# A change to a kernel

A Trainium2 kernel in raw Bass. Each change is traced through the code before it is run; then its result is given, and at the end why.

## The inputs

From the reference program:

~~~python
kernel_name = 'mk_lm_tower_d1_tok_ids512_r4_755688'
~~~

The reference program's inputs, by name, type and shape:

~~~text
x: int32 [32, 512]
L0_tok_pos_table: float32 [512, 128]
L0_tok_nest_table: float32 [16, 128]
L0_tok_seg_table: float32 [8, 128]
L0_tok_W: float32 [384, 128]
L0_attn_qkv_w: float32 [384, 128]
L0_attn_qkv_b: float32 [384]
L0_attn_out_w: float32 [128, 128]
L0_attn_out_b: float32 [128]
L0_ffn_gate_w: float32 [4, 128]
L0_ffn_thr_w: float32 [1, 128]
L0_ffn_fc1_w: float32 [4, 128, 128]
L0_ffn_lora_A: float32 [4, 128, 16]
L0_ffn_lora_B: float32 [4, 16, 128]
L0_ffn_fc2_w: float32 [4, 128, 128]
~~~

## The kernel

This version passes the check below. Parts that the changes do not touch are left out, as marked.

~~~python
from contextlib import ExitStack
import concourse.bass as bass
from concourse import mybir
ALU = mybir.AluOpType
ACT = mybir.ActivationFunctionType
AX = mybir.AxisListType
F32 = mybir.dt.float32
BF16 = mybir.dt.bfloat16
I32 = mybir.dt.int32
P = 128
NSEQ, S = 32, 512
NT = S // P
NH, HC = 8, 16
NE, NR = 4, 16
Q = 32
NNEST, NSEG = 16, 8
SEGROW = 64
HOT = 96
STK = 6 * HC
KROWS = STK + 3 * NH
SLOTS = 16
WREP = 1
TILES = NH * NT
MSTART = 8
RING, MIX = 3, 4
U = 4
HB, H2 = 5, 2
PE_ORDER = [("max", 0), ("scores", 0), ("product", 0), ("scores", 1), ("max", 1), ("values", 0)]
PRODUCTS = [
    ("project", -2), ("embed", 4), ("fc1_3", -3), ("low", -3), ("none", None), ("xn2T", -2), ("out", -3), ("gates", -2),
    ("turn_gates", -2), ("q", 4), ("fc1_0", -2), ("mT", 1), ("fc1_1", -2), ("k", 4), ("fc1_2", -2), ("v", 4),
]
BESIDE = (3, 7, 11)
ACT_WORK = [
    (1, 2, "qk", 3, 0), (2, 2, "relu", -3, 3), (3, 1, "qk", 3, 1), (4, 0, "ctx", -1, 1), (5, 2, "xn2T", -2, 0),
    (8, 0, "gates", -2, 0), (9, 0, "gate_exp", -2, 0), (10, 1, "relu", -2, 0),
    (12, 0, "mT", 1, 0), (12, 0, "ctx", 0, 0), (12, 1, "wT", -2, 0), (12, 1, "rT", 4, 0), (13, 0, "relu", -2, 1),
    (14, 1, "relu", -2, 2), (15, 2, "v", 4, 0),
]
DVE_WORK = [
    (0, 1, "add_attention", -2, 0), (1, 0, "stats2", -2, 0), (1, 1, "stats2", -2, 1), (2, 0, "moments2", -2, 0),
    (2, 1, "add_pos", 4, 0), (3, 0, "stats1", 4, 0), (3, 1, "stats1", 4, 1), (4, 0, "weigh", -3, 0),
    (5, 0, "moments1", 4, 0), (6, 1, "finish", -3, 0), (7, 1, "invert_den", -1, 0),
    (8, 1, "gate", -2, 0), (9, 1, "gate", -2, 1), (10, 0, "gate", -2, 2), (10, 0, "gate", -2, 3),
    (10, 1, "add_qk", 4, 0), (14, 0, "add_qk", 4, 1), (15, 2, "hot", 5, 0),
]
POOL_WORK = [
    ("scale", 3, 0), ("add_bias", 3, 0), ("scale", 3, 1), ("rstd2", -2, 0), ("norm2", -2, 0),
    ("second", 3, 0), ("residual", 3, 0), ("third", 3, 0), ("rstd1", 4, 0),
    ("second", 3, 1), ("residual", 3, 1), ("third", 3, 1), ("normalise", -1, 0), ("v", 3, 0),
]
SP_WORK = [
    ("ids", 5, 0), ("piece", 3, (0, 0)), ("piece", 3, (1, 0)), ("den_out", -1, 1), ("piece", 3, (0, 1)), ("den_in", -1, 0),
    ("piece", 3, (0, 2)), ("out", -3, 0), ("piece", 3, (1, 1)), ("rden_out", -1, 0), ("piece", 3, (1, 2)),
    ("rden_in", -1, 0), ("den_out", 0, 0), ("max_in", 1, 0), ("weights_out", -2, 0), ("rstd_out", 4, 0),
    ("weights_in", -2, 0), ("rstd_in", 4, 0), ("stack", 3, 0), ("stack", 3, 1),
]
EPS = 1e-5
QSCALE = HC ** -0.5
STACK = [(0, 0, 3), (3 * HC, 1, 2), (5 * HC, 2, 1)]
def tower(nc, x, posT, catT, consts, ident, tokW, qkvT, qkb, bv, ob, woT, wo_q, gateT, fc1T, loA, loBT, fc2T, out):
    ids_dram = nc.dram_tensor("ids_dram", (NSEQ, 2, S), BF16, kind="Internal").ap()
    stack_dram = nc.dram_tensor("stack_dram", (2, HC, 3, NH, S), BF16, kind="Internal").ap()
    den_dram = nc.dram_tensor("den_dram", (NH, S), F32, kind="Internal").ap()
    rden_dram = nc.dram_tensor("rden_dram", (2, 4, 2, S), F32, kind="Internal").ap()
    rstd_dram = nc.dram_tensor("rstd_dram", (NT, P), F32, kind="Internal").ap()
    w_dram = nc.dram_tensor("w_dram", (NE, WREP, S), F32, kind="Internal").ap()
    with ExitStack() as ctx:
        def sb(name, shape, dt=F32):
            return ctx.enter_context(nc.sbuf_tensor(name, shape, dt))
        def sem(name):
            return ctx.enter_context(nc.semaphore(name))
        sc = ctx.enter_context(nc.psum_tensor("sc", [P, RING, S], F32))
        pv = ctx.enter_context(nc.psum_tensor("pv", [P, S], F32))
        mix = ctx.enter_context(nc.psum_tensor("mix", [P, MIX, S], F32))
        def aux(name, n=NT):
            bank = mix[:, (3 * [p for p, _ in PRODUCTS].index(name) + 1) % MIX]
            return bank if n == 1 else bank.rearrange("p (j n) -> p j n", j=n)
        def max_bank(m):
            return mix[:, (3 * ((MSTART + m // 2) % SLOTS) + 2 * (m % 2)) % MIX]
        probs = sb("probs", [P, 8, 2, S])
        posT_sb = probs[:, 6, 0, :]
        fc2T_sb = probs[:, 6, 1, :].rearrange("p (e n) -> p e n", e=NE)
        catT_sb = sb("catT_sb", [P, HOT])
        const_sb = sb("const_sb", [P, 4 + NH])
        id32 = sb("id32", [P, P])
        id16 = sb("id16", [P, P], BF16)
# ... lines 88 to 99 left out
        exp_w = sb("exp_w", [P, P])
        posW = sb("posW", [P, NT, P])
        obias = sb("obias", [P, P])
# ... lines 103 to 107 left out
        after = sb("after", [P, 1])
# ... lines 109 to 120 left out
        rstd1 = sb("rstd1", [P, 2, NT])
# ... lines 122 to 128 left out
        kstk = sb("kstk", [P, U, NH, S], BF16)
# ... lines 130 to 132 left out
        mT = sb("mT", [3 * NH, S], BF16)
# ... lines 134 to 160 left out
        wT, rT = turned[0:NT * NE, :], turned[Q:Q + NT, :]
# ... lines 162 to 173 left out
        s_heads = sem("s_heads")
        s_set = sem("s_set")
        s_setmm = sem("s_setmm")
        s_setcp = sem("s_setcp")
# ... lines 178 to 181 left out
        s_const = sem("s_const")
# ... lines 183 to 188 left out
        s_rTmm, s_rT = sem("s_rTmm"), sem("s_rT")
        s_centre, s_foldmm, s_fold, s_fold2mm, s_pos = (sem(n) for n in ("s_centre", "s_foldmm", "s_fold", "s_fold2mm", "s_pos"))
# ... lines 191 to 197 left out
        s_stk = [sem(f"s_stk{a}") for a in "qk"]
        s_mxmm, s_max = sem("s_mxmm"), sem("s_max")
        s_mp = sem("s_mp")
        s_mTmm, s_mT, s_mrow = sem("s_mTmm"), sem("s_mT"), sem("s_mrow")
# ... lines 202 to 218 left out
        def upto(eng, s, b, per=1, k=None):
            k = per if k is None else k
            if isinstance(b, int):
                value = min(per * b + k, per * NSEQ)
                if value > 0:
                    eng.wait_ge(s, value)
            else:
                eng.wait_ge(s, b * per + k)
        def ring_free(eng, s, b, i):
            upto(eng, s, b, TILES, i - RING + 1 if i >= RING else min(i - 1, 0))
        def runs(b):
            return not isinstance(b, int) or 0 <= b < NSEQ
        def steps(eng, step):
            for t in range(-5, NSEQ + 3):
                step(t, t % U)
        block = ctx.enter_context(nc.Block())
        @block.sync
        def _(sp):
            sp.dma_start(xi, x).then_inc(s_x, 16)
            for dst, src in [(posT_sb, posT), (tokW_sb[:], tokW), (catT_sb[:], catT), (const_sb[:], consts), (id32[:], ident)]:
                sp.dma_start(dst, src).then_inc(s_emb_w, 16)
            sp.wait_ge(s_idset, 2)
# ... lines 241 to 243 left out
            sp.wait_ge(s_idsout, 16)
            sp.wait_ge(s_zrow, 32)
            def load_ids(b):
                upto(sp, s_hot, b - 1)
                sp.dma_start(ids_b[0:SEGROW, :], ids_dram[b, 0].partition_broadcast(SEGROW)).then_inc(s_ids, 16)
                sp.dma_start(ids_b[SEGROW:HOT, :], ids_dram[b, 1].partition_broadcast(HOT - SEGROW)).then_inc(s_ids, 16)
            def store_piece(b, side, p):
                upto(sp, (s_pc0, s_pc1, s_pc2)[p], b, 2, side + 1)
                if p == 0:
                    upto(sp, s_stk[side], b - 1, 48)
                sp.dma_start(stack_dram[side, :, p].rearrange("c h s -> h c s"),
                             pieces[:, side, p, :]).then_inc(s_pcout[side], 16)
            def load_qstack(b, u):
                upto(sp, s_pcout[0], b, 48)
                upto(sp, s_score, b - U, TILES)
                for row, p, n in STACK:
                    sp.dma_start(qstk[row:row + n * HC, u, :, :],
                                 stack_dram[0, :, p].unsqueeze(1).broadcast_to([HC, n, NH, S])).then_inc(s_stk[0], 16)
            def load_kstack(b, u):
                upto(sp, s_pcout[1], b, 48)
                upto(sp, s_score, b - U, TILES)
                for row, _, n in STACK:
                    sp.dma_start(kstk[row:row + n * HC, u, :, :], stack_dram[1, :, 0:n]).then_inc(s_stk[1], 16)
            def store_den(b, g, u):
                upto(sp, s_ctx, b, 2, g + 1)
                upto(sp, s_denin, b - 1, 16)
                row = (HC, 0)[g]
                sp.dma_start(den_dram[4 * g:4 * g + 4], ctx_sb[row:P:Q, u % 2, g, :]).then_inc(s_denout, 16)
            def store_weights(b):
                upto(sp, s_wT, b)
                upto(sp, s_win, b - 1, 16)
                for r in range(WREP):
                    sp.dma_start(w_dram[:, r].rearrange("e (j n) -> j e n", n=P), wT).then_inc(s_wout, 16)
            def load_max(b, u):
                upto(sp, s_mT, b)
                sp.dma_start(qstk[STK:KROWS, u, :, :],
                             mT[:].unsqueeze(1).broadcast_to([3 * NH, NH, S])).then_inc(s_mrow, 16)
            def load_den(b):
                upto(sp, s_denout, b, 32)
                upto(sp, s_rden, b - 1)
                sp.dma_start(den[:], den_dram.rearrange("h (k s) -> (h k) s", s=Q)).then_inc(s_denin, 16)
            def store_rden(b):
                for g in range(2):
                    upto(sp, s_rdin[g], b - 1, 16)
                upto(sp, s_rden, b)
                for g in range(2):
                    sp.dma_start(rden_dram[g, :, g].rearrange("q (k s) -> q k s", s=Q),
                                 rden[64 * g:64 * g + 64, :]).then_inc(s_rdout, 16)
# ... lines 292 to 299 left out
            def store_rstd(b):
                upto(sp, s_rT, b)
                upto(sp, s_rstdin, b - 1, 16)
                sp.dma_start(rstd_dram, rT).then_inc(s_rstdout, 16)
            def load_rstd(b):
                upto(sp, s_scaled, b - 1, 2)
                upto(sp, s_rstdout, b, 16)
                sp.dma_start(rstdb[:], rstd_dram.rearrange("j p -> (j p)").partition_broadcast(P)).then_inc(s_rstdin, 16)
            def load_weights(b):
                upto(sp, s_low, b - 1)
                upto(sp, s_wout, b, 16 * WREP)
                sp.dma_start(wrow[:], w_dram.rearrange("e r s -> (e r) s").unsqueeze(1).broadcast_to([NE * WREP, Q // WREP, S])
                             ).then_inc(s_win, 16)
            def store_out(b):
                upto(sp, s_out, b)
                sp.dma_start(out[b].rearrange("(j p) d -> p j d", p=P), out_sb[:]).then_inc(s_store, 16)
            work = {
                "ids": lambda b, u, _: load_ids(b),
                "piece": lambda b, u, part: store_piece(b, *part),
                "stack": lambda b, u, side: (load_qstack, load_kstack)[side](b, u),
                "den_in": lambda b, u, _: load_den(b),
                "rden_out": lambda b, u, _: store_rden(b),
                "rden_in": lambda b, u, _: load_rden(b),
                "weights_in": lambda b, u, _: load_weights(b),
                "max_in": lambda b, u, _: load_max(b, u),
                "den_out": lambda b, u, g: store_den(b, g, u),
                "weights_out": lambda b, u, _: store_weights(b),
                "out": lambda b, u, _: store_out(b),
                "rstd_out": lambda b, u, _: store_rstd(b),
                "rstd_in": lambda b, u, _: load_rstd(b),
            }
            def step(t, u):
                for name, ahead, part in SP_WORK:
                    if runs(t + ahead):
                        work[name](t + ahead, (u + ahead) % U, part)
            nc.disable_value_cache = True
            steps(sp, step)
            nc.disable_value_cache = False
            sp.wait_ge(s_store, 16 * NSEQ)
        @block.gpsimd
        def _(pool):
            for v in range(U):
                pool.memset(vals[:, v, :, 0:4, HC:Q], 1.0).then_inc(s_pconst, 1)
                pool.memset(vals[:, v, :, 4:NH, 0:HC], 1.0).then_inc(s_pconst, 1)
            def rstd(b, mv, ve, rs, s_mv, s_ve, s_rs):
                upto(pool, s_mv, b, NT)
                pool.tensor_tensor(ve[:], mv[:, :, 1], eps_sb[:], ALU.add).then_inc(s_ve, 1)
                upto(pool, s_ve, b)
                pool.tensor_tensor(rs, ve[:], minus_half[:], ALU.pow).then_inc(s_rs, 1)
            def rstd_first(b):
                upto(pool, s_v, b - 2, 2)
                upto(pool, s_rTmm, b - 2)
                rstd(b, mv1, ve1, rstd1[:, b % 2], s_mv1, s_ve1, s_rstd1)
            def rstd_second(b):
                upto(pool, s_xn2, b - 1)
                rstd(b, mv2, ve2, rstd2[:], s_mv2, s_ve2, s_rstd2)
            def add_bias(b, u):
                upto(pool, s_h, b)
                upto(pool, s_h2, b - HB)
                pool.tensor_tensor(hb_sb[:, b % HB], h_sb[:], obias[:].unsqueeze(1).broadcast_to([P, NT, P]),
                                   ALU.add).then_inc(s_hb, 1)
            def residual(b, side):
                upto(pool, s_pc0, b, 2, side + 1)
                pool.tensor_tensor(qkr[:, side, :], qk32[:, side, :], pieces[:, side, 0, :],
                                   ALU.subtract).then_inc(s_res0, 1)
            def second(b, side):
                upto(pool, s_pc0, b, 2, side + 1)
                upto(pool, s_pcout[side], b - 1, 48)
                pool.tensor_tensor(pieces[:, side, 1, :], qk32[:, side, :], pieces[:, side, 0, :],
                                   ALU.subtract).then_inc(s_pc1, 1)
            def norm2(b, u):
                upto(pool, s_mv2, b, NT)
                upto(pool, s_xn2Tmm, b - 1)
                pool.tensor_tensor(xn2[:], h2[:, b % H2], mv2[:, :, 0:1].broadcast_to([P, NT, P]),
                                   ALU.subtract).then_inc(s_hc2, 1)
                upto(pool, s_rstd2, b)
                upto(pool, s_hc2, b)
                pool.tensor_tensor(xn2[:], xn2[:], rstd2[:].unsqueeze(2).broadcast_to([P, NT, P]),
                                   ALU.mult).then_inc(s_xn2, 1)
            def third(b, side):
                upto(pool, s_pc1, b, 2, side + 1)
                upto(pool, s_res0, b, 2, side + 1)
                upto(pool, s_pcout[side], b - 1, 48)
                pool.tensor_tensor(pieces[:, side, 2, :], qkr[:, side, :], pieces[:, side, 1, :],
                                   ALU.subtract).then_inc(s_pc2, 1)
            def scale(b, side):
                upto(pool, s_rstdin, b, 16)
                upto(pool, s_raw, b, 2, side + 1)
                pool.tensor_tensor(qk32[:, side, :], qk32[:, side, :], rstdb[:], ALU.mult).then_inc(s_scaled, 1)
            def value(b, u):
                upto(pool, s_v32, b)
                pool.tensor_tensor(v32[:], v32[:], posV[:].rearrange("p j (h c) -> p j h c", h=NH),
                                   ALU.add).then_inc(s_vpos, 1)
                upto(pool, s_vpos, b)
                upto(pool, s_rstd1, b)
                upto(pool, s_pv, b - U, 8)
                for g, col in ((0, 0), (1, HC)):
                    pool.tensor_tensor(vals[:, u, :, 4 * g:4 * g + 4, col:col + HC], v32[:, :, 4 * g:4 * g + 4],
                                       rstd1[:, b % 2].unsqueeze(2).unsqueeze(3).broadcast_to([P, NT, 4, HC]),
                                       ALU.mult).then_inc(s_v, 1)
            def normalise(b, u):
                for g in range(2):
                    upto(pool, s_rdin[g], b, 16)
                    pool.tensor_tensor(ctxh[:, g, :], ctx_sb[:, u % 2, g, :], rdenb[:, g, :],
                                       ALU.mult).then_inc(s_ctxh, 1)
                upto(pool, s_ctxh, b, 2)
                upto(pool, s_projmm, b - 1)
                pool.tensor_tensor(ctxn[:], ctxh[:, 0, :], ctxh[:, 1, :], ALU.add).then_inc(s_ctxn, 1)
            pool.wait_ge(s_setcp, 4)
            pool.wait_ge(s_const, 3)
            pool.wait_ge(s_pos, 3)
            work = {
                "rstd1": lambda b, u, _: rstd_first(b),
                "rstd2": lambda b, u, _: rstd_second(b),
                "scale": lambda b, u, side: scale(b, side),
                "v": lambda b, u, _: value(b, u),
                "residual": lambda b, u, side: residual(b, side),
                "second": lambda b, u, side: second(b, side),
                "third": lambda b, u, side: third(b, side),
                "norm2": lambda b, u, _: norm2(b, u),
                "add_bias": lambda b, u, _: add_bias(b, u),
                "normalise": lambda b, u, _: normalise(b, u),
            }
            def step(t, u):
                for name, ahead, part in POOL_WORK:
                    if runs(t + ahead):
                        work[name](t + ahead, (u + ahead) % U, part)
            steps(pool, step)
        @block.scalar
        def _(act):
            weights = [(qkvT_sb, qkvT), (loBT_sb[:], loBT), (fc2T_sb, fc2T), (bv_sb[:], bv), (ob_sb[:], ob), (woT_sb[:], woT),
                       (qkb_sb[:], qkb), (wo_q_sb[:], wo_q), (gateT_sb[:], gateT),
                       (fc1T_sb[:], fc1T), (loA_sb[:], loA)]
            for dst, src in weights:
# ... lines 434 to 437 left out
            act.wait_ge(s_foldmm, 1)
            act.copy(posWT, sc[:, 0]).then_inc(s_fold, 1)
            act.wait_ge(s_foldmm, 2)
            act.copy(catWT, sc[:, 1, 0:HOT]).then_inc(s_fold, 1)
            act.wait_ge(s_foldmm, 3)
            act.mul(qkvC[:, 0], sc[:, 2, 0:P], QSCALE).then_inc(s_fold, 1)
            act.copy(qkvC[:, 1:3], sc[:, 2, P:3 * P].rearrange("p (i n) -> p i n", i=2)).then_inc(s_fold, 1)
            for side in range(2):
                act.wait_ge(s_fold2mm, 2 + side)
                act.copy(posQK[:, side, :], sc[:, 1 + side]).then_inc(s_pos, 1)
            act.wait_ge(s_fold2mm, 4)
            act.copy(posV[:], pv[:].rearrange("p (j n) -> p j n", j=NT)).then_inc(s_pos, 1)
            act.copy(kstk[STK:KROWS, 0, :, :],
                     const_sb[STK:KROWS, 4:4 + NH].unsqueeze(2).broadcast_to([3 * NH, NH, S])).then_inc(s_const, 1)
            act.wait_ge(s_const, 4)
            for u in range(1, U):
                act.dma_start(kstk[STK:KROWS, u, :, :], kstk[STK:KROWS, 0, :, :]).then_inc(s_heads, 16)
            def exp(b, i):
                c = i // 2
                upto(act, s_score, b, TILES, i + 1)
                if i % 8 == 0:
                    upto(act, s_pv, b, 8, 2 * (c // 4) - 2)
                act.activation(probs[:, c % 8, i % 2], sc[:, i % RING], ACT.Exp).then_inc(s_exp, 1)
            def copy_qk(b, side):
                upto(act, s_scaled, b, 2, side + 1)
                act.activation(qk32[:, side, :], qk32[:, side, :], ACT.Identity,
                               bias=(qb_sb[:], qkb_sb[:, 1:2])[side]).then_inc(s_qk32, 1)
                upto(act, s_qk32, b, 2, side + 1)
                upto(act, s_pcout[side], b - 1, 48)
                act.copy(pieces[:, side, 0, :], qk32[:, side, :]).then_inc(s_pc0, 1)
            def copy_v(b):
                upto(act, s_vmm, b)
                upto(act, s_v, b - 1, 2)
                act.copy(v32[:], aux("v", 1).rearrange("p (j h c) -> p j h c", j=NT, h=NH)).then_inc(s_v32, 1)
            def copy_mT(b):
                upto(act, s_mTmm, b)
                upto(act, s_mrow, b - 1, 16)
                act.copy(mT[:], aux("mT", 1)[0:3 * NH]).then_inc(s_mT, 1)
            def copy_ctx(b, g, u):
                upto(act, s_pv, b, 8, 4 * g + 4)
                upto(act, s_ctxh, b - 2, 2, g + 1)
                upto(act, s_denout, b - 2, 32)
                act.copy(ctx_sb[:, u % 2, g, :], pv[:]).then_inc(s_ctx, 1)
            def copy_xn2T(b):
                upto(act, s_xn2Tmm, b)
                upto(act, s_fc1mm, b - 1, NE)
                act.copy(xn2T[:], aux("xn2T", 1)).then_inc(s_xn2T, 1)
            def copy_gates(b):
                upto(act, s_gatmm, b)
                upto(act, s_turnmm, b - 1)
                act.copy(gat[:], aux("gates", 1)[:, 0:P]).then_inc(s_gat, 1)
            def gate_exp(b):
                upto(act, s_gate, b, 13, 3)
                upto(act, s_gate, b - 1, 13, 7)
                act.activation(lexp[:], lsub[:], ACT.Exp).then_inc(s_gexp, 1)
            def copy_wT(b):
                upto(act, s_wTmm, b)
                upto(act, s_wout, b - 1, 16 * WREP)
                act.copy(wT, aux("mT", 1)[Q:Q + NT * NE, 0:P]).then_inc(s_wT, 1)
            def copy_rT(b):
                upto(act, s_rTmm, b)
                upto(act, s_rstdout, b - 1, 16)
                act.copy(rT, aux("mT", 1)[2 * Q:2 * Q + NT, 0:P]).then_inc(s_rT, 1)
            def relu(b, e):
                upto(act, s_fc1mm, b, NE, e + 1)
                upto(act, s_lomm, b - 1)
                act.activation(hid[:, e, :], aux(f"fc1_{e}", 1), ACT.Relu).then_inc(s_hid, 1)
            work = {
                "qk": lambda b, u, side: copy_qk(b, side),
                "v": lambda b, u, _: copy_v(b),
                "xn2T": lambda b, u, _: copy_xn2T(b),
                "relu": lambda b, u, e: relu(b, e),
                "wT": lambda b, u, _: copy_wT(b),
                "rT": lambda b, u, _: copy_rT(b),
                "mT": lambda b, u, _: copy_mT(b),
                "ctx": lambda b, u, g: copy_ctx(b, g, u),
                "gates": lambda b, u, _: copy_gates(b),
                "gate_exp": lambda b, u, _: gate_exp(b),
            }
            def step(t, u):
                for c in range(SLOTS):
                    for place in range(3):
                        for name, ahead, part in [w[2:] for w in ACT_WORK if w[:2] == (c, place)]:
                            if runs(t + ahead):
                                work[name](t + ahead, (u + ahead) % U, part)
                        if place < 2 and runs(t):
                            exp(t, 2 * c + place)
            steps(act, step)
        @block.tensor
        def _(pe):
            pe.wait_ge(s_emb_w, 16 * 5)
            for j in range(NT):
                mm = pe.matmul(mix[:, 0, j * P:(j + 1) * P], posT_sb[:, j * P:(j + 1) * P], tokW_sb[:, 0, :], start=True, stop=True)
            mm.then_inc(s_setmm, 1)
            pe.matmul(mix[0:SEGROW, 1, 0:P], catT_sb[:, 0:SEGROW], tokW_sb[:, 1, :], start=True, stop=True)
            pe.matmul(mix[SEGROW:HOT, 1, 0:P], catT_sb[:, SEGROW:HOT], tokW_sb[:, 2, :], start=True, stop=True).then_inc(s_setmm, 1)
            pe.matmul(sc[:, 0], tokW_sb[:, 0, :], posT_sb, start=True, stop=True).then_inc(s_foldmm, 1)
            pe.matmul(sc[:, 1, 0:SEGROW], tokW_sb[:, 1, :], catT_sb[:, 0:SEGROW], start=True, stop=True)
# ... lines 536 to 538 left out
            pe.matmul(sc[:, 2, 0:3 * P], centre, qkvT_sb.rearrange("p i n -> p (i n)"), start=True, stop=True).then_inc(s_foldmm, 1)
            for e in range(NE):
                mm = pe.matmul(mix[Q * e:Q * e + Q, 2, 0:P], loBT_sb[:, e, :], fc2T_sb[:, e, :], start=True, stop=True)
            mm.then_inc(s_setmm, 1)
            pe.matmul(pv[:, 0:P], bv_sb[:].broadcast_to([P, P]), woT_sb[:], start=True, stop=False)
            pe.wait_ge(s_const, 1)
            pe.matmul(pv[:, 0:P], ones_sb[:], ob_sb[:], start=False, stop=True).then_inc(s_setmm, 1)
            pe.wait_ge(s_fold, 4)
            pe.matmul(sc[0:HOT, 0, 0:3 * P], catWT, qkvC.rearrange("p i n -> p (i n)"), start=True, stop=True).then_inc(s_fold2mm, 1)
            pe.wait_ge(s_setcp, 4)
            pe.wait_ge(s_table, 1)
            pe.wait_ge(s_pconst, 2 * U)
            pe.wait_ge(s_const, 3)
            def fold_positions():
                for side in range(2):
                    pe.matmul(sc[:, 1 + side], qkvC[:, side], posWT, start=True, stop=True).then_inc(s_fold2mm, 1)
                for j in range(NT):
                    mm = pe.matmul(pv[:, j * P:(j + 1) * P], posWT[:, j * P:(j + 1) * P], qkvC[:, 2], start=True, stop=True)
                mm.then_inc(s_fold2mm, 1)
            def scores_T(b, i, u):
                c, g = i // 2, i // 16
                half, h = c // 4 % 2, 4 * g + c % 4
                j = 2 * half + i % 2
                if i == 0:
                    upto(pe, s_mrow, b, 16)
                if i == 0 and isinstance(b, int) and b == 0:
                    pe.wait_ge(s_const, 4)
                    pe.wait_ge(s_heads, 16 * (U - 1))
                    pe.wait_ge(s_setcp, 5)
                    pe.wait_ge(s_pos, 3)
                ring_free(pe, s_exp, b, i)
                pe.matmul(sc[:, i % RING, :], kstk[0:KROWS, u, h, j * P:(j + 1) * P],
                          qstk[0:KROWS, u, h, :], start=True, stop=True).then_inc(s_score, 1)
            def values(b, r, jj, u):
                g, half = r // 2, r % 2
                if r == 0 and jj == 0:
                    upto(pe, s_v, b, 2)
                if jj == 0:
# ... lines 577 to 584 left out
            def scores(b, m, u):
# ... lines 586 to 589 left out
                pe.matmul(max_bank(m), qstk[0:STK, u, h, j * P:(j + 1) * P],
                          kstk[0:STK, u, h, :], start=True, stop=True).then_inc(s_mxmm, 1)
            def embed(b):
                upto(pe, s_hot, b)
                for j in range(NT):
                    mm = pe.matmul(aux("embed")[:, j, :], onehot[:, j * P:(j + 1) * P], table[:, 0], start=True, stop=True)
                mm.then_inc(s_embmm, 1)
            def turn(b, name, src, ready, n_ready, signal):
                upto(pe, ready, b, n_ready)
                for j in range(NT):
                    mm = pe.transpose(aux(name)[:, j, :], src[:, j, :], id32[:])
                mm.then_inc(signal, 1)
            def qk(b, side):
                upto(pe, s_hot, b)
                if b == 0:
                    pe.wait_ge(s_table, 2)
                pe.matmul(aux("qk"[side], 1), table[:, 1 + side], onehot[:], start=True, stop=True).then_inc((s_qmm, s_kmm)[side], 1)
            def v(b):
                upto(pe, s_hot, b)
                for j in range(NT):
                    mm = pe.matmul(aux("v")[:, j, :], onehot[:, j * P:(j + 1) * P], table[:, 3], start=True, stop=True)
                mm.then_inc(s_vmm, 1)
            def turn_max(b):
                upto(pe, s_mp, b, 4)
                for j in range(NT):
                    mm = pe.matmul(aux("mT")[0:3 * NH, j, :], mpc[:, j].rearrange("p a h -> p (a h)"), id16[:],
                                   start=True, stop=True)
                mm.then_inc(s_mTmm, 1)
            def project(b):
                upto(pe, s_ctxn, b)
                for j in range(NT):
                    mm = pe.matmul(aux("project")[:, j, :], ctxn[:, j * P:(j + 1) * P], wo_q_sb[:], start=True, stop=True)
                mm.then_inc(s_projmm, 1)
            def gates(b):
                upto(pe, s_xn2T, b)
                for j in range(NT):
                    mm = pe.matmul(aux("gates", 1)[Q * j:Q * j + Q, 0:P], gateT_sb[:], xn2T[:, j * P:(j + 1) * P],
                                   start=True, stop=True)
                mm.then_inc(s_gatmm, 1)
            def turn_gates(b):
                upto(pe, s_gat, b)
                pe.transpose(aux("turn_gates", 1)[:, 0:P], gat[:], id32[:]).then_inc(s_turnmm, 1)
            def fc1(b, e):
                upto(pe, s_xn2T, b)
                pe.matmul(aux(f"fc1_{e}", 1), fc1T_sb[:, e, :], xn2T[:], start=True, stop=True).then_inc(s_fc1mm, 1)
            def low_rank(b):
                upto(pe, s_hid, b, NE)
                for e in range(NE):
                    mm = pe.matmul(aux("low", 1)[Q * e:Q * e + Q], loA_sb[:, e, :], hid[:, e, :], start=True, stop=True)
                mm.then_inc(s_lomm, 1)
            def turn_weights(b):
                upto(pe, s_gate, b, 13)
                pe.matmul(aux("mT", 1)[Q:2 * Q, 0:P], wts[:].rearrange("p j e -> p (j e)"), id32[:],
                          start=True, stop=True).then_inc(s_wTmm, 1)
            def turn_rstd(b):
                upto(pe, s_rstd1, b)
                pe.matmul(aux("mT", 1)[2 * Q:2 * Q + NT, 0:P], rstd1[:, b % 2], id32[:],
                          start=True, stop=True).then_inc(s_rTmm, 1)
            def experts_out(b):
                upto(pe, s_low, b)
                for j in range(NT):
                    mm = pe.matmul(aux("out")[:, j, :], low[:, j * P:(j + 1) * P], exp_w[:], start=True, stop=True)
                mm.then_inc(s_outmm, 1)
            products = {
# ... lines 654 to 656 left out
                "xn2T": (lambda b: turn(b, "xn2T", xn2, s_xn2, 1, s_xn2Tmm), (s_xn2T, 1, 1)),
                "gates": (gates, (s_gat, 1, 1)),
                "turn_gates": (turn_gates, (s_gate, 13, 3)),
                "fc1_0": (lambda b: fc1(b, 0), (s_hid, NE, 1)),
                "fc1_1": (lambda b: fc1(b, 1), (s_hid, NE, 2)),
                "fc1_2": (lambda b: fc1(b, 2), (s_hid, NE, 3)),
                "fc1_3": (lambda b: fc1(b, 3), (s_hid, NE, 4)),
                "embed": (embed, (s_h, 1, 1)),
                "low": (low_rank, (s_low, 1, 1)),
                "mT": (turn_max, (s_mT, 1, 1)),
                "project": (project, (s_h2, 1, 1)),
                "out": (experts_out, (s_out, 1, 1)),
            }
            def mix_user(t, n):
                t, c, kind = t + n // (3 * SLOTS), n // 3 % SLOTS, n % 3
                if kind == 1:
                    name, ahead = PRODUCTS[c]
                    if name == "none":
                        return -1, (s_h, 1, 1)
                    if name == "mT" and runs(t + 4):
                        return t + 4, (s_rT, 1, 1)
                    if name == "mT" and runs(t - 2):
                        return t - 2, (s_wT, 1, 1)
                    return t + ahead, products[name][1]
                return t + (2 if c >= MSTART else 1), (s_max, TILES, 2 * ((c - MSTART) % SLOTS) + kind // 2 + 1)
            def mix_free(t, n):
                for before in range(n - MIX, -6 * SLOTS, -MIX):
                    b, (read, per, k) = mix_user(t, before)
                    if runs(b):
                        upto(pe, read, b, per, k)
                        return
            def row_tile(t, u, c, i):
                ahead = 2 if c >= MSTART else 1
                if runs(t + ahead):
                    mix_free(t, 3 * c + 2 * i)
                    scores(t + ahead, 2 * ((c - MSTART) % SLOTS) + i, (u + ahead) % U)
            def product(t, c):
                name, ahead = PRODUCTS[c]
                if name == "none":
                    return
                if name == "mT":
                    if runs(t + 1) or runs(t - 2) or runs(t + 4):
                        mix_free(t, 3 * c + 1)
                    if runs(t + 1):
                        turn_max(t + 1)
                    if runs(t - 2):
                        turn_weights(t - 2)
                    if runs(t + 4):
# ... lines 705 to 708 left out
            def step(t, u):
                for c in range(SLOTS):
                    if t == -4 and c == 2:
                        fold_positions()
                    if t == -4 and c == 8:
                        product(t, 11)
                    for what, i in PE_ORDER:
                        if what == "values" and c in BESIDE and t > -4:
                            product(t, c)
                        if what == "scores" and runs(t):
                            scores_T(t, 2 * c + i, u)
                        if what == "max":
                            row_tile(t, u, c, i)
                        if what == "product" and c not in BESIDE:
                            product(t, c)
                        if what == "values" and c % 2 == 1:
                            r, jj = c // 4 - 1, c // 2 % 2
                            if r >= 0 and runs(t):
                                values(t, r, jj, u)
                            if r < 0 and runs(t - 1):
                                values(t - 1, 3, jj, (u - 1) % U)
# ... lines 730 to 733 left out
        def _(dve):
            n_set = [0]
            def link(ins):
                n_set[0] += 1
                ins.then_inc(s_set, 1)
                dve.wait_ge(s_set, n_set[0])
            link(dve.memset(zeros, 0.0))
            dve.memset(wts[:], 0.0)
            dve.memset(ones_sb[:], 1.0).then_inc(s_const, 1)
            dve.wait_ge(s_x, 16)
            link(dve.tensor_copy(xf, xi))
# ... lines 745 to 759 left out
            dve.wait_ge(s_emb_w, 16 * 5)
            dve.tensor_copy(id16[:], id32[:]).then_inc(s_const, 1)
            dve.tensor_scalar(centre, id32[:], -1.0 / P, None, ALU.add).then_inc(s_centre, 1)
            dve.memset(eps_sb[:], EPS)
            dve.memset(minus_half[:], -0.5).then_inc(s_const, 1)
            dve.wait_ge(s_setmm, 1)
            dve.tensor_copy(posW[:], mix[:, 0].rearrange("p (j n) -> p j n", j=NT)).then_inc(s_setcp, 1)
            dve.wait_ge(s_setmm, 2)
            dve.tensor_copy(tab[0][:, 0:P], mix[0:HOT, 1, 0:P]).then_inc(s_setcp, 1)
            dve.wait_ge(s_setmm, 3)
            dve.tensor_copy(exp_w[:], mix[:, 2, 0:P]).then_inc(s_setcp, 1)
            dve.wait_ge(s_setmm, 4)
            dve.tensor_copy(obias[:], pv[:, 0:P]).then_inc(s_setcp, 1)
            def cut_table(a, b):
                n = (b - a) * P
                full, second, third, first = (x[:, 0:n] for x in tab)
                low16, mid16 = tab16[:, 0, 0:n], tab16[:, 1, 0:n]
                link(dve.tensor_copy(low16, full))
                link(dve.tensor_tensor(second, full, low16, ALU.subtract))
                link(dve.tensor_copy(mid16, second))
                link(dve.tensor_tensor(third, second, mid16, ALU.subtract))
                link(dve.tensor_scalar(first, low16, const_sb[0:HOT, 1:2], None, ALU.mult))
                link(dve.scalar_tensor_tensor(full, mid16, const_sb[0:HOT, 2:3], first, ALU.mult, ALU.add))
                dve.scalar_tensor_tensor(table[:, a:b].rearrange("p i n -> p (i n)"), third, const_sb[0:HOT, 3:4], full,
                                         ALU.mult, ALU.add).then_inc(s_table, 1)
            def cut_folded():
                dve.wait_ge(s_table, 1)
                dve.wait_ge(s_fold2mm, 1)
                dve.tensor_copy(tab[0][:, 0:3 * P], sc[0:HOT, 0, 0:3 * P]).then_inc(s_setcp, 1)
                dve.wait_ge(s_setcp, 5)
                cut_table(1, 4)
            dve.wait_ge(s_setcp, 2)
            cut_table(0, 1)
            def hot(b):
                upto(dve, s_ids, b, 32)
                upto(dve, s_embmm, b - 1)
                upto(dve, s_vmm, b - 1)
                dve.tensor_scalar(onehot[:], ids_b[:], const_sb[0:HOT, 0:1], None, ALU.is_equal).then_inc(s_hot, 1)
            def add_pos(b):
                upto(dve, s_embmm, b)
                upto(dve, s_hb, b - 1)
                upto(dve, s_bn1, b - 1, NT)
                dve.tensor_tensor(h_sb[:], aux("embed"), posW[:], ALU.add).then_inc(s_h, 1)
            def add_qk(b, side):
                upto(dve, (s_qmm, s_kmm)[side], b)
                if b == 0:
                    dve.wait_ge(s_pos, 2)
                upto(dve, s_pc1, b - 1, 2, side + 1)
                upto(dve, s_res0, b - 1, 2, side + 1)
                dve.tensor_tensor(qk32[:, side, :], aux("qk"[side], 1), posQK[:, side, :], ALU.add).then_inc(s_raw, 1)
            def stats(b, src, bn, s_src, s_bn, half):
                upto(dve, s_src, b)
                for j in (2 * half, 2 * half + 1):
                    dve.bn_stats(bn[:, j, :], src[:, j, :]).then_inc(s_bn, 1)
            def moments(b, bn, mv, s_bn, s_mv):
                upto(dve, s_bn, b, NT)
                dve.memset(after[:], 0.0)
                for j in range(NT):
                    dve.bn_aggr(mv[:, j, :], bn[:, j, :]).then_inc(s_mv, 1)
            def row_max(b, m):
                upto(dve, s_mxmm, b, 32, m + 1)
                dve.tensor_reduce(negmax[:, m // NT, m % NT:m % NT + 1], max_bank(m), AX.X, ALU.max,
                                  negate=True).then_inc(s_max, 1)
            def cut_max(b):
                nm = negmax[:].rearrange("p h j -> p j h")
                upto(dve, s_max, b, 32)
                upto(dve, s_mTmm, b - 1)
                dve.tensor_copy(mpc[:, :, 0, :], nm).then_inc(s_mp, 1)
                upto(dve, s_mp, b, 4, 1)
                dve.tensor_tensor(mres[:], nm, mpc[:, :, 0, :], ALU.subtract).then_inc(s_mp, 1)
                upto(dve, s_mp, b, 4, 2)
                dve.tensor_copy(mpc[:, :, 1, :], mres[:]).then_inc(s_mp, 1)
                upto(dve, s_mp, b, 4, 3)
                dve.tensor_tensor(mpc[:, :, 2, :], mres[:], mpc[:, :, 1, :], ALU.subtract).then_inc(s_mp, 1)
            def invert_den(b):
                upto(dve, s_denin, b, 16)
                upto(dve, s_rdout, b - 1, 16)
                dve.reciprocal(rden[:], den[:]).then_inc(s_rden, 1)
            def add_attention(b, u):
                upto(dve, s_projmm, b)
                upto(dve, s_hb, b)
                upto(dve, s_hc2, b - H2)
                dve.tensor_tensor(h2[:, b % H2], aux("project"), hb_sb[:, b % HB], ALU.add).then_inc(s_h2, 1)
# ... lines 843 to 863 left out
            def gate_third(b):
                upto(dve, s_gate, b, 13, 8)
                dve.tensor_scalar(gsel[:], gad[:], 0.0, None, ALU.max).then_inc(s_gate, 1)
                upto(dve, s_gate, b, 13, 9)
                dve.tensor_reduce(wsum[:], gsel[:], AX.X, ALU.add).then_inc(s_gate, 1)
# ... lines 869 to 877 left out
            def weigh(b):
                upto(dve, s_lomm, b)
                upto(dve, s_win, b, 16)
                upto(dve, s_outmm, b - 1)
                dve.tensor_tensor(low[:], aux("low", 1), wrow[:], ALU.mult).then_inc(s_low, 1)
            def finish(b, u):
                upto(dve, s_outmm, b)
                upto(dve, s_store, b - 1, 16)
                dve.tensor_tensor(out_sb[:], aux("out"), h2[:, b % H2], ALU.add).then_inc(s_out, 1)
            def tile_max(t, c, i):
                ahead = 2 if c >= MSTART else 1
                if runs(t + ahead):
                    row_max(t + ahead, 2 * ((c - MSTART) % SLOTS) + i)
            work = {
                "hot": lambda b, u, _: hot(b),
                "add_pos": lambda b, u, _: add_pos(b),
                "add_qk": lambda b, u, side: add_qk(b, side),
                "stats1": lambda b, u, half: stats(b, h_sb, bn1, s_h, s_bn1, half),
                "moments1": lambda b, u, _: moments(b, bn1, mv1, s_bn1, s_mv1),
# ... lines 897 to 899 left out
                "moments2": lambda b, u, _: moments(b, bn2, mv2, s_bn2, s_mv2),
                "gate": lambda b, u, part: (gate_first, gate_second, gate_third, gate_fourth)[part](b),
                "weigh": lambda b, u, _: weigh(b),
                "finish": lambda b, u, _: finish(b, u),
            }
            def step(t, u):
                for c in range(SLOTS):
                    if c == MSTART and runs(t + 1):
                        cut_max(t + 1)
                    if t == -4 and c == 6:
                        cut_folded()
                    for place in range(3):
                        for name, ahead, part in [w[2:] for w in DVE_WORK if w[:2] == (c, place)]:
                            if runs(t + ahead):
                                work[name](t + ahead, (u + ahead) % U, part)
                        if place < 2:
                            tile_max(t, c, place)
            steps(dve, step)
_INS = ["x", "posT", "catT", "consts", "ident", "tokW", "qkvT", "qkb", "bv", "ob", "woT", "wo_q", "gateT", "fc1T",
        "loA", "loBT", "fc2T"]
def kernel(**inputs):
# ... lines 921 to 926 left out
    catT = np.concatenate([nestT, nestT, nestT, np.zeros((P, SEGROW - 3 * NNEST), f32),
                           segT, segT, segT, np.zeros((P, HOT - SEGROW - 3 * NSEG), f32)], axis=1)
    qkv = a["attn_qkv_w"].reshape(NH, 3, HC, P)
    qkvb = a["attn_qkv_b"].reshape(NH, 3, HC)
    woT = a["attn_out_w"].T
    wo_q = woT.reshape(2, 4, HC, P).transpose(1, 0, 2, 3)
    gateT = np.zeros((P, Q), f32)
    gateT[:, 0:NE] = a["ffn_gate_w"].T
# ... lines 935 to 959 left out
    args = [nc.dram_tensor(f"in_{k}", arrays[f"in_{k}"].shape, mybir.dt.from_np(arrays[f"in_{k}"].dtype),
                           kind="ExternalInput").ap() for k in _INS]
    args.append(nc.dram_tensor("out", (NSEQ, S, P), F32, kind="ExternalOutput").ap())
# ... lines 963 to 966 left out
~~~

## The check

Each version is built for the chip and then run in the instruction-level simulator with its race detector on. The run must end, and the outputs must be finite and agree with the reference within bounds. A version can fail by a data race, a semaphore race, a deadlock, NaN or inf, wrong values, a read of memory that it has not written, or a refusal by the build. The simulator fills memory that was never written with NaN and refuses most reads of bytes that still belong to an earlier tile.

## Change 1, to the kernel above

~~~diff
--- before.py
+++ after.py
@@ -28,21 +28,21 @@
 PE_ORDER = [("max", 0), ("scores", 0), ("product", 0), ("scores", 1), ("max", 1), ("values", 0)]
 PRODUCTS = [
     ("project", -2), ("embed", 4), ("fc1_3", -3), ("low", -3), ("none", None), ("xn2T", -2), ("out", -3), ("gates", -2),
-    ("turn_gates", -2), ("q", 4), ("fc1_0", -2), ("mT", 1), ("fc1_1", -2), ("k", 4), ("fc1_2", -2), ("v", 4),
+    ("turn_gates", -2), ("fc1_0", -2), ("fc1_1", -2), ("mT", 1), ("q", 4), ("fc1_2", -2), ("k", 4), ("v", 4),
 ]
 BESIDE = (3, 7, 11)
 ACT_WORK = [
     (1, 2, "qk", 3, 0), (2, 2, "relu", -3, 3), (3, 1, "qk", 3, 1), (4, 0, "ctx", -1, 1), (5, 2, "xn2T", -2, 0),
-    (8, 0, "gates", -2, 0), (9, 0, "gate_exp", -2, 0), (10, 1, "relu", -2, 0),
-    (12, 0, "mT", 1, 0), (12, 0, "ctx", 0, 0), (12, 1, "wT", -2, 0), (12, 1, "rT", 4, 0), (13, 0, "relu", -2, 1),
-    (14, 1, "relu", -2, 2), (15, 2, "v", 4, 0),
+    (8, 0, "gates", -2, 0), (9, 0, "gate_exp", -2, 0), (9, 1, "relu", -2, 0), (10, 1, "relu", -2, 1),
+    (12, 0, "rT", 4, 0), (12, 0, "mT", 1, 0), (12, 0, "ctx", 0, 0), (12, 1, "wT", -2, 0), (13, 1, "relu", -2, 2),
+    (15, 2, "v", 4, 0),
 ]
 DVE_WORK = [
     (0, 1, "add_attention", -2, 0), (1, 0, "stats2", -2, 0), (1, 1, "stats2", -2, 1), (2, 0, "moments2", -2, 0),
     (2, 1, "add_pos", 4, 0), (3, 0, "stats1", 4, 0), (3, 1, "stats1", 4, 1), (4, 0, "weigh", -3, 0),
     (5, 0, "moments1", 4, 0), (6, 1, "finish", -3, 0), (7, 1, "invert_den", -1, 0),
     (8, 1, "gate", -2, 0), (9, 1, "gate", -2, 1), (10, 0, "gate", -2, 2), (10, 0, "gate", -2, 3),
-    (10, 1, "add_qk", 4, 0), (14, 0, "add_qk", 4, 1), (15, 2, "hot", 5, 0),
+    (13, 0, "add_qk", 4, 0), (15, 0, "add_qk", 4, 1), (15, 2, "hot", 5, 0),
 ]
 POOL_WORK = [
     ("scale", 3, 0), ("add_bias", 3, 0), ("scale", 3, 1), ("rstd2", -2, 0), ("norm2", -2, 0),
@@ -50,17 +50,26 @@
     ("second", 3, 1), ("residual", 3, 1), ("third", 3, 1), ("normalise", -1, 0), ("v", 3, 0),
 ]
 SP_WORK = [
-    ("ids", 5, 0), ("piece", 3, (0, 0)), ("piece", 3, (1, 0)), ("den_out", -1, 1), ("piece", 3, (0, 1)), ("den_in", -1, 0),
-    ("piece", 3, (0, 2)), ("out", -3, 0), ("piece", 3, (1, 1)), ("rden_out", -1, 0), ("piece", 3, (1, 2)),
-    ("rden_in", -1, 0), ("den_out", 0, 0), ("max_in", 1, 0), ("weights_out", -2, 0), ("rstd_out", 4, 0),
-    ("weights_in", -2, 0), ("rstd_in", 4, 0), ("stack", 3, 0), ("stack", 3, 1),
+    ("piece", 3, (0, 0)), ("piece", 3, (1, 0)), ("den_out", -1, 1), ("piece", 3, (0, 1)), ("den_in", -1, 0),
+    ("piece", 3, (0, 2)), ("ids", 5, 0), ("out", -3, 0), ("piece", 3, (1, 1)), ("rden_out", -1, 0), ("piece", 3, (1, 2)),
+    ("rden_in", -1, 0), ("rstd_out", 4, 0), ("den_out", 0, 0), ("max_in", 1, 0), ("weights_out", -2, 0),
+    ("rstd_in", 4, 0), ("weights_in", -2, 0), ("stack", 3, 0), ("stack", 3, 1),
+]
+SP_FILL = [
+    ("ids", 5, 0), ("piece", 3, (0, 0)), ("piece", 3, (1, 0)), ("piece", 3, (0, 1)), ("piece", 3, (0, 2)),
+    ("piece", 3, (1, 1)), ("rstd_out", 4, 0), ("rstd_in", 4, 0), ("piece", 3, (1, 2)), ("stack", 3, 0), ("stack", 3, 1),
+    ("max_in", 1, 0),
+]
+POOL_FILL = [
+    ("add_bias", 3, 0), ("scale", 3, 0), ("scale", 3, 1), ("rstd1", 4, 0),
+    ("second", 3, 0), ("residual", 3, 0), ("third", 3, 0), ("second", 3, 1), ("residual", 3, 1), ("third", 3, 1), ("v", 3, 0),
 ]
 EPS = 1e-5
 QSCALE = HC ** -0.5
 STACK = [(0, 0, 3), (3 * HC, 1, 2), (5 * HC, 2, 1)]
 def tower(nc, x, posT, catT, consts, ident, tokW, qkvT, qkb, bv, ob, woT, wo_q, gateT, fc1T, loA, loBT, fc2T, out):
     ids_dram = nc.dram_tensor("ids_dram", (NSEQ, 2, S), BF16, kind="Internal").ap()
-    stack_dram = nc.dram_tensor("stack_dram", (2, HC, 3, NH, S), BF16, kind="Internal").ap()
+    stack_dram = nc.dram_tensor("stack_dram", (2, 2, HC, 3, NH, S), BF16, kind="Internal").ap()
     den_dram = nc.dram_tensor("den_dram", (NH, S), F32, kind="Internal").ap()
     rden_dram = nc.dram_tensor("rden_dram", (2, 4, 2, S), F32, kind="Internal").ap()
     rstd_dram = nc.dram_tensor("rstd_dram", (NT, P), F32, kind="Internal").ap()
@@ -250,20 +259,20 @@
             def store_piece(b, side, p):
                 upto(sp, (s_pc0, s_pc1, s_pc2)[p], b, 2, side + 1)
                 if p == 0:
-                    upto(sp, s_stk[side], b - 1, 48)
-                sp.dma_start(stack_dram[side, :, p].rearrange("c h s -> h c s"),
+                    upto(sp, s_stk[side], b - 2, 48)
+                sp.dma_start(stack_dram[b % 2, side, :, p].rearrange("c h s -> h c s"),
                              pieces[:, side, p, :]).then_inc(s_pcout[side], 16)
             def load_qstack(b, u):
                 upto(sp, s_pcout[0], b, 48)
                 upto(sp, s_score, b - U, TILES)
                 for row, p, n in STACK:
                     sp.dma_start(qstk[row:row + n * HC, u, :, :],
-                                 stack_dram[0, :, p].unsqueeze(1).broadcast_to([HC, n, NH, S])).then_inc(s_stk[0], 16)
+                                 stack_dram[b % 2, 0, :, p].unsqueeze(1).broadcast_to([HC, n, NH, S])).then_inc(s_stk[0], 16)
             def load_kstack(b, u):
                 upto(sp, s_pcout[1], b, 48)
                 upto(sp, s_score, b - U, TILES)
                 for row, _, n in STACK:
-                    sp.dma_start(kstk[row:row + n * HC, u, :, :], stack_dram[1, :, 0:n]).then_inc(s_stk[1], 16)
+                    sp.dma_start(kstk[row:row + n * HC, u, :, :], stack_dram[b % 2, 1, :, 0:n]).then_inc(s_stk[1], 16)
             def store_den(b, g, u):
                 upto(sp, s_ctx, b, 2, g + 1)
                 upto(sp, s_denin, b - 1, 16)
@@ -329,7 +338,7 @@
                 "rstd_in": lambda b, u, _: load_rstd(b),
             }
             def step(t, u):
-                for name, ahead, part in SP_WORK:
+                for name, ahead, part in (SP_FILL if t < -1 else SP_WORK):
                     if runs(t + ahead):
                         work[name](t + ahead, (u + ahead) % U, part)
             nc.disable_value_cache = True
@@ -388,6 +397,8 @@
                 pool.tensor_tensor(qk32[:, side, :], qk32[:, side, :], rstdb[:], ALU.mult).then_inc(s_scaled, 1)
             def value(b, u):
                 upto(pool, s_v32, b)
+                if b == 0:
+                    pool.wait_ge(s_pos, 3)
                 pool.tensor_tensor(v32[:], v32[:], posV[:].rearrange("p j (h c) -> p j h c", h=NH),
                                    ALU.add).then_inc(s_vpos, 1)
                 upto(pool, s_vpos, b)
@@ -407,7 +418,6 @@
                 pool.tensor_tensor(ctxn[:], ctxh[:, 0, :], ctxh[:, 1, :], ALU.add).then_inc(s_ctxn, 1)
             pool.wait_ge(s_setcp, 4)
             pool.wait_ge(s_const, 3)
-            pool.wait_ge(s_pos, 3)
             work = {
                 "rstd1": lambda b, u, _: rstd_first(b),
                 "rstd2": lambda b, u, _: rstd_second(b),
@@ -421,7 +431,7 @@
                 "normalise": lambda b, u, _: normalise(b, u),
             }
             def step(t, u):
-                for name, ahead, part in POOL_WORK:
+                for name, ahead, part in (POOL_FILL if t < -1 else POOL_WORK):
                     if runs(t + ahead):
                         work[name](t + ahead, (u + ahead) % U, part)
             steps(pool, step)
@@ -447,11 +457,12 @@
                 act.copy(posQK[:, side, :], sc[:, 1 + side]).then_inc(s_pos, 1)
             act.wait_ge(s_fold2mm, 4)
             act.copy(posV[:], pv[:].rearrange("p (j n) -> p j n", j=NT)).then_inc(s_pos, 1)
-            act.copy(kstk[STK:KROWS, 0, :, :],
-                     const_sb[STK:KROWS, 4:4 + NH].unsqueeze(2).broadcast_to([3 * NH, NH, S])).then_inc(s_const, 1)
-            act.wait_ge(s_const, 4)
-            for u in range(1, U):
-                act.dma_start(kstk[STK:KROWS, u, :, :], kstk[STK:KROWS, 0, :, :]).then_inc(s_heads, 16)
+            def fill_heads():
+                act.copy(kstk[STK:KROWS, 0, :, :],
+                         const_sb[STK:KROWS, 4:4 + NH].unsqueeze(2).broadcast_to([3 * NH, NH, S])).then_inc(s_const, 1)
+                act.wait_ge(s_const, 4)
+                for u in range(1, U):
+                    act.dma_start(kstk[STK:KROWS, u, :, :], kstk[STK:KROWS, 0, :, :]).then_inc(s_heads, 16)
             def exp(b, i):
                 c = i // 2
                 upto(act, s_score, b, TILES, i + 1)
@@ -516,6 +527,8 @@
             }
             def step(t, u):
                 for c in range(SLOTS):
+                    if t == -4 and c == 13:
+                        fill_heads()
                     for place in range(3):
                         for name, ahead, part in [w[2:] for w in ACT_WORK if w[:2] == (c, place)]:
                             if runs(t + ahead):
@@ -545,11 +558,12 @@
             pe.matmul(pv[:, 0:P], ones_sb[:], ob_sb[:], start=False, stop=True).then_inc(s_setmm, 1)
             pe.wait_ge(s_fold, 4)
             pe.matmul(sc[0:HOT, 0, 0:3 * P], catWT, qkvC.rearrange("p i n -> p (i n)"), start=True, stop=True).then_inc(s_fold2mm, 1)
-            pe.wait_ge(s_setcp, 4)
+            pe.wait_ge(s_setcp, 2)
             pe.wait_ge(s_table, 1)
             pe.wait_ge(s_pconst, 2 * U)
             pe.wait_ge(s_const, 3)
             def fold_positions():
+                pe.wait_ge(s_setcp, 4)
                 for side in range(2):
                     pe.matmul(sc[:, 1 + side], qkvC[:, side], posWT, start=True, stop=True).then_inc(s_fold2mm, 1)
                 for j in range(NT):
@@ -766,10 +780,6 @@
             dve.tensor_copy(posW[:], mix[:, 0].rearrange("p (j n) -> p j n", j=NT)).then_inc(s_setcp, 1)
             dve.wait_ge(s_setmm, 2)
             dve.tensor_copy(tab[0][:, 0:P], mix[0:HOT, 1, 0:P]).then_inc(s_setcp, 1)
-            dve.wait_ge(s_setmm, 3)
-            dve.tensor_copy(exp_w[:], mix[:, 2, 0:P]).then_inc(s_setcp, 1)
-            dve.wait_ge(s_setmm, 4)
-            dve.tensor_copy(obias[:], pv[:, 0:P]).then_inc(s_setcp, 1)
             def cut_table(a, b):
                 n = (b - a) * P
                 full, second, third, first = (x[:, 0:n] for x in tab)
@@ -782,6 +792,11 @@
                 link(dve.scalar_tensor_tensor(full, mid16, const_sb[0:HOT, 2:3], first, ALU.mult, ALU.add))
                 dve.scalar_tensor_tensor(table[:, a:b].rearrange("p i n -> p (i n)"), third, const_sb[0:HOT, 3:4], full,
                                          ALU.mult, ALU.add).then_inc(s_table, 1)
+            def copy_weights():
+                dve.wait_ge(s_setmm, 3)
+                dve.tensor_copy(exp_w[:], mix[:, 2, 0:P]).then_inc(s_setcp, 1)
+                dve.wait_ge(s_setmm, 4)
+                dve.tensor_copy(obias[:], pv[:, 0:P]).then_inc(s_setcp, 1)
             def cut_folded():
                 dve.wait_ge(s_table, 1)
                 dve.wait_ge(s_fold2mm, 1)
@@ -906,6 +921,8 @@
                 for c in range(SLOTS):
                     if c == MSTART and runs(t + 1):
                         cut_max(t + 1)
+                    if t == -4 and c == 0:
+                        copy_weights()
                     if t == -4 and c == 6:
                         cut_folded()
                     for place in range(3):
~~~

### Trace

1. The hunks in order.
   - PRODUCTS is reordered, so `aux` banks move: fc1_0 to bank 0, fc1_1 to 3, mT stays at 2, q to 1, fc1_2 to 0, k to 3, v stays at 2.
   - ACT_WORK moves the relus. At slot 12 place 0, `rT` now comes before `mT` and `ctx`; `wT` stays at place 1.
   - DVE_WORK moves add_qk to slots 13 and 15.
   - SP_WORK is reordered, and SP_FILL and POOL_FILL are added for t < -1.
   - stack_dram is doubled by b % 2, and store_piece waits `s_stk` of b-2.
   - Pool's `s_pos` wait moves into `value`.
   - ACT's head fill moves to t=-4, c=13.
   - PE's `s_setcp` wait drops to 2, with 4 in fold_positions.
   - DVE's exp_w and obias copies move to t=-4, c=0.

2. Startup on PE: is a bank overwritten before DVE copies it? At t=-5 no product runs, since the largest ahead is 4. At t=-4, c=1, embed(0) writes bank (3+1)%4=0, which the posW copy read as `s_setcp` 1; PE has waited for 2. Bank 2 (exp_w) and pv (obias) are next written by product 11 at c=8 and by fold_positions at c=2. The latter begins with `pe.wait_ge(s_setcp, 4)`. Closed.

3. Can copy_weights deadlock? DVE reaches it after hot(0) at t=-5. That needs `s_ids` from SP, whose first fill entry is load_ids(0). copy_weights needs `s_setmm` 3 and 4, issued by PE before its steps. PE's embed(0) at c=1 needs hot(0), `s_table` 1 and `s_setcp` 2, all earlier on DVE. No cycle. `s_setcp` keeps the order posW, tab, exp_w, obias, folded, so 5 still means the folded copy.

4. Pool without the initial `s_pos` wait: the only printed Pool reader of the folded positions is `value`, which waits 3 at b=0. add_qk(0) on DVE waits `s_pos` 2. Whether buffers in the omitted lines alias the folding weights cannot be seen, and nothing rests on that.

5. fill_heads writes kstk rows 96 to 119; load_kstack writes rows 0 to 95. scores_T at b=0, i=0 waits `s_const` 4 and `s_heads` 48. On ACT, rT(0) at t=-4, c=12 precedes it and needs turn_rstd(0), issued at c=8 after rstd1(0), Pool's first fill work at t=-4. Closed.

6. stack_dram and `s_stk`: can loads of b-2 and b-1 mix in one count? store_piece(2) at t=-1 waits 48, and load 1 was issued at t=-2. At t=-2 SP passes rstd_out(2), which waits `s_rT`(2), before stack(1). PE issues turn_rstd(2) at c=11, after the max scores of sequence 0 start at c=8; those must consume load 0. The wait lines of `scores` are left out, but as far as the printed lines go, load 0 has ended before load 1 is issued. The b % 2 index agrees in store and loads. No fault is established here.

7. The new banks and `mix_free`: n and n+4 share a bank, and `mix_user` is derived from PRODUCTS, so q, k and the fc1 entries follow automatically. fc1_0 at c=9 is followed in its bank by n=32, the max1 of c=10; it waits `s_hid` count 1, and relu 0 is at (9,1), after an exp whose scores PE has already issued. q (n=37) is followed by n=41, at c=13 kind 2, and add_qk at (13,0) waits only `s_qmm`. Closed.

8. The mT bank has three readers: mT rows 0–23, wT rows 32–47, rT rows 64–67, all in bank 34%4=2. What does its next user wait for? n=38, which is c=12 kind 2, calls mix_free, lands on n=34, and mix_user says:
   `if name == "mT" and runs(t + 4): return t + 4, (s_rT, 1, 1)`.
   It waits for `s_rT` alone. In the kernel before the change, ACT's order was mT, ctx, wT, rT, so rT's completion covered the others in ACT's queue. Now the order is `(12, 0, "rT", 4, 0), (12, 0, "mT", 1, 0), (12, 0, "ctx", 0, 0), (12, 1, "wT", -2, 0)`. rT completes first, so its count says nothing about mT or wT.

9. First trip where this matters: at t=-2, `runs(t+1)` is false, so only rT uses the bank. At t=-1, mT(0) and rT(3) both run. PE issues turn_max(0) and turn_rstd(3) at c=11, beside place. At c=12, `("max", 1)` calls row_tile, runs(1) holds, and `scores(1, 9)` writes max_bank(9): slot (8+4)%16=12, index (36+2)%4=2. The bank is the same. Its mix_free wait is `s_rT` of b=3, i.e. value 4. ACT raises that, then starts `act.copy(mT[:], aux("mT", 1)[0:3 * NH])`. The score matmul writes all 128 partitions of bank 2, rows 0–23 included.

10. Could another wait order them? At t=-1 no exp and no scores_T run. In steady trips ring_free at i=25 asks for 23 exps, the last being index 22 in slot 11 place 0, still before ACT's slot 12. q between them waits `s_hot` and `s_max`. The omitted lines in `scores` cannot be quoted; its natural input is the stacks of sequence 1, whose loads SP issues at t=-2, before turn_max(0) at t=-1 exists. `s_mT` and `s_mrow` are waited by PE only at scores_T(0,0), in t=0. No printed line closes it.

11. Consequence: TensorE writes and ScalarE reads one bank and the same quadrant, unordered. The Trainium skill says that such a pair raises a collision and must be guarded by semaphore per bank and quadrant. From t=2 on, wT(t-2) is exposed in the same way, even later in ACT's queue, behind ctx, which waits on `s_pv`.

12. Remaining places: SP takes rstd_out before den_out and rstd_in before weights_in; this agrees with ACT's rT-first order, and no cycle appears. Fill lists omit only work with negative or zero ahead, which cannot run at t < -1. A deadlock is not seen.

13. Weighing: the lost cover over the mT and wT copies is present on every schedule as a missing order, first at t=-1, before any output. Wrong values could follow, but the race detector should meet the unordered bank 2 access first. The forecast is a data race in PSUM.

Verdict before the run: it fails with a data race (chance of passing: 4 in 100).

### Result

The version failed with a data race.

~~~text
PsumBankConflict: PSUM bank conflict (core 0): PE WRITE(mix) and the earlier Activation READ(mix) both use PSUM bank 6, partitions 0-31, and nothing orders them: the earlier instruction is Activation instruction #43 and engine PE is only synchronized with Activation instructions through #42.
Prior Instruction I-3956 : ACT TensorCopy wait:S[s_mTmm]>=1 out=[dt.bfloat16@mT_set:[[512, 24], [1, 512]]] in=[dt.float32@mix_set+1024:[[2048, 24], [1, 512]]]  update:S[s_mT]++1
Current Instruction I-7893 :  PE Matmult wait:S[s_rT]>=4 out=[dt.float32@mix_set+1024:[[2048, 128], [1, 512]]] in=[dt.bfloat16@kstk_set+5120:[[16384, 96], [1, 512]], dt.bfloat16@qstk_set+5248:[[16384, 96], [1, 128]]] start_tensor_calc=True stop_tensor_calc=True tile_size=(128, 128) tile_position=(0, 0)  update:S[s_mxmm]++1
~~~

## Trying a fix

Steps 8 and 9 found this: the message's bank 6 is bank 2 of `mix`, I-3956 is `copy_mT(0)`, and I-7893 is `scores(1, 9)`, waiting for `s_rT` 4. The guard in `mix_user` must name the last of ACT's copies, including step 11's `wT`.

~~~diff
--- before.py
+++ after.py
@@ -688,8 +688,8 @@
                     if name == "none":
                         return -1, (s_h, 1, 1)
-                    if name == "mT" and runs(t + 4):
-                        return t + 4, (s_rT, 1, 1)
                     if name == "mT" and runs(t - 2):
                         return t - 2, (s_wT, 1, 1)
+                    if name == "mT" and not runs(t + 1):
+                        return t + 4, (s_rT, 1, 1)
                     return t + ahead, products[name][1]
                 return t + (2 if c >= MSTART else 1), (s_max, TILES, 2 * ((c - MSTART) % SLOTS) + kind // 2 + 1)
~~~

The guard becomes `s_rT` for t from -4 to -2, `s_mT` from -1 to 1, and `s_wT` from 2 to 33: each time ACT's last copy. `wT` follows exp 24, whose scores PE issues before `("max", 1)` of slot 12, so no cycle appears. At t=34 nothing runs. The steady steps of the reordered lists have not yet been reached by the run, and left-out waits may hide another fault, which is the main risk. Chance of passing: 86 in 100.

The patched version passed the check.

The pass confirms that no second fault remains for the check; the patched version was not run on a chip. The patch cures the fault: PE waits for the last copy, and so for all three, before a matmul that writes all 128 partitions. `rT` still runs first, but it no longer frees the bank early from t=-1 on. The sentence "At t=34 nothing runs" above is too wide: none of the three users of the `mT` entry runs there, but work with ahead -3, such as `fc1_3`, `low` and `out` of sequence 31, does. By the printed lines, moving `rT` back behind `wT` in `ACT_WORK` would also restore the cover, at the price of that part of the change; this was not run.

## Why change 1 failed

Two engines on one PSUM bank and quadrant must be ordered by a semaphore: the Trainium skill's rule, and the check's. A semaphore of one copy covers only that copy and the copies ahead of it in ACT's strict FIFO queue. Before the change the awaited copy was the last of its slot, which covered the rest. A run on a chip could go wrong: the skill records a collision error and wrong reads on overlap.

The trace in hindsight. The forecast of a data race in PSUM was right; steps 8 and 9 decided it.
Step 7, "add_qk at (13,0) waits only `s_qmm`", is false: `add_qk` also waits `s_pc1` and `s_res0` of b-1, and `s_pos` at b=0; the patched version's pass shows that this did no harm in the check.
Step 10, "`s_mT` and `s_mrow` are waited by PE only at scores_T(0,0)", is false: of the two, scores_T waits `s_mrow` alone, at i=0 of every sequence, and `s_mT` is waited by SP in `load_max`.
Step 11, "From t=2 on, wT(t-2) is exposed", is too wide: from t=28 to 33 `runs(t + 4)` fails and `s_wT` is waited, so the exposure runs from t=2 to 27. The message does not name that second exposure; the patched version removes it.
Step 12, "SP takes rstd_out before den_out", holds only of `("den_out", 0, 0)`: `("den_out", -1, 1)` still comes before `rstd_out`.
Steps 6 and 10 leaned on the left-out waits of `scores`. The failing result settles step 10's doubt; the patched version's pass settles those of steps 6 and 12 for the check.

To carry over. When copies out of a shared PSUM bank are reordered on one engine, check that the bank's next writer is still ordered after every copy that reads a quadrant it writes, in the first trips, middle trips and last trips separately.
